# A change to a kernel

A Trainium2 kernel in raw Bass. Each change is traced through the code before it is run; then its result is given, and at the end why.

## The inputs

The reference program's inputs, by name, type and shape:

~~~text
x: float32 [8, 2048, 128]
adj: float32 [2048, 2048]
L0_gnn_Theta1: float32 [640, 128]
L0_gnn_bias: float32 [128]
L1_gnn_w: float32 [128, 128]
L1_gnn_a_src: float32 [128]
L1_gnn_a_dst: float32 [128]
~~~

## The kernel

This version passes the check below. Parts that the changes do not touch are left out, as marked.

~~~python
import concourse.bass as bass
from concourse import mybir
from contextlib import ExitStack
F32 = mybir.dt.float32
F32R = mybir.dt.float32r
BF16 = mybir.dt.bfloat16
I32 = mybir.dt.int32
ALU = mybir.AluOpType
ACT = mybir.ActivationFunctionType
AX = mybir.AxisListType
RMAX = bass.bass_isa.ReduceOp.max
P = 128
B, N, D = 8, 2048, 128
HB = B // 2
W = HB * D
NT = N // P
Q = 4
KQ = NT // Q
# ... lines 19 to 26 left out
GB = HB - 1
SPAN = 64.0
FAR = 1e30
DMA = 16
def wait_alone(eng, sem, value, passed):
    eng.wait_ge(sem, value)
    eng.sem_inc(passed, 1)
def wait(eng, sem, value):
    if not isinstance(value, int) or value > 0:
        eng.wait_ge(sem, value)
TILES = 8
CHUNKS = 2 * TILES
MT = 4
PRODUCTS = 14
LAST = PRODUCTS * CHUNKS
RAW = ((0, 0), (0, 1), (0, 0), (1, 1), (1, 1), (1, 0), (0, 1), (0, 0), (0, 1), None, None, (1, 1), None, None)
SUMS = {2: 0, 3: 1, 5: 2, 6: 3}
# ... lines 44 to 53 stand in the diff
         dict(Z11=3, Z21=1, Z12=0, Z22=2, R12=5, R11=4, R22=3, R21=1))
ADDS = (0, 1, 1, 2, 1, 2, 1)
CLOSING = (1, 4, 5, 6)
LAST_STORES = ((0, 2), (2, 4), (4, 5), (5, 6))
JOBS = 2 * NT
FEW = {9: (4, 0, 1, 2, 3, 0, 1, 2), 12: (4, 0, 1, 2, 3, 4, 0, 1), 13: (2, 3, 4, 0, 1, 2, 3, 4)}
def job_place(j):
    if j < NT:
        return 0, j
    return 1, (j - NT) // 2 + TILES * ((j - NT) % 2)
def project_slot(j):
    return j - 2
def done_slot(n, m):
    return n * CHUNKS + TILES * (m // MT + 1)
def closing_place(i):
    m = i % TILES
    return ((0, m), (0, TILES + m), (1, TILES + m), (1, m))[i // TILES % 4]
def closing_slot(i):
# ... lines 72 to 74 left out
    return done_slot(7 * (group // 4) + CLOSING[group % 4], m) + m % MT
# ... lines 76 to 89 left out
def acc_bank(n, m):
    if n < 2:
        return m % MT
    if n in FEW:
        return FEW[n][m]
    return (bank_turn(n, m) + MT) % 8
def acc_before(n, m):
    bank = acc_bank(n, m)
    for turn in range(bank_turn(n, m) - 1, -1, -1):
        if acc_bank(*divmod(turn, TILES)) == bank:
# ... lines 100 to 104 left out
def layers(nc, wide, ident, part_stored, x, adj, theta, bias, gw, a_src, a_dst, z_dram, s_dram, mt_dram, x1_dram, g_dram, ds_dram, pad_dram, out):
    ctx = ExitStack()
    with ctx:
        def sb(name, shape, dt=F32):
            return ctx.enter_context(nc.sbuf_tensor(name, shape, dt))
        def sem(name):
            return ctx.enter_context(nc.semaphore(name))
        with nc.sbuf_tensor("blocks", [P, 6, TILES, W], F32) as blocks:
# ... lines 113 to 115 left out
        scaled = sb("scaled", [P, NT, D])
        x1_t = sb("x1_t", [P, 2, NT, D])
        with nc.sbuf_tensor("parts", [P, TILES, 2, W], F32R) as parts:
# ... lines 119 to 121 left out
        a_hi = sb("a_hi", [P, Q, KQ, P], F32R)
        a_lo = sb("a_lo", [P, Q, KQ, P], F32R)
        xt = sb("xt", [P, 4, HB, D])
        h = sb("h", [P, 2, W])
        ht = sb("ht", [P, 2, W])
        zin = sb("zin", [P, 2, W])
        z_st = sb("z_st", [P, 2, 2, W])
        with nc.sbuf_tensor("h_hi", [P, 2, W], F32R) as h_hi, nc.sbuf_tensor("h_lo", [P, 2, W], F32R) as h_lo:
            pass
        g1 = sb("g1", [P, NT, GE])
        with nc.sbuf_tensor("mask", [P, Q, KQ * P], BF16) as mask, nc.sbuf_tensor("mask_t", [P, Q, KQ * P], BF16) as mask_t:
            pass
        g0 = sb("g0", [P, NT, GE])
        with nc.sbuf_tensor("t_hi", [P, 2, D], F32R) as t_hi, nc.sbuf_tensor("t_lo", [P, 2, D], F32R) as t_lo:
# ... lines 136 to 139 left out
        t_cat = sb("t_cat", [P, 3, D])
        bias_b = sb("bias_b", [P, D])
        w_ext = sb("w_ext", [P, D + 2])
        bst = sb("bst", [P, 4, HB, 6])
        mv = sb("mv", [P, 4, HB, 2])
        sd = sb("sd", [P, 4, HB])
        rstd = sb("rstd", [P, 4, HB])
        nmr = sb("nmr", [P, 4, HB])
        eps_t = sb("eps_t", [P, 1])
        eps_root = sb("eps_root", [P, 1])
        dm = sb("dm", [P, 2, 7])
        span = sb("span", [P, 2])
        rq = sb("rq", [P, 2, 2, NT])
        rden = sb("rden", [P, NT])
        top = sb("top", [2, 1])
        top_diag = sb("top_diag", [2, 2])
# ... lines 156 to 161 stand in the diff
        x1 = [x1_t[:, e] for e in range(2)]
# ... lines 163 to 168 stand in the diff
        w_t = ds_keep[:, :, :, :].rearrange("p k b t -> p (k b t)")
# ... lines 170 to 175 stand in the diff
        set_up = sem("set_up")
        w_done = sem("w_done")
        x_in = [sem(f"x_in{k}") for k in range(4)]
        bn_done = sem("bn_done")
        var_ready = sem("var_ready")
        sd_ready = sem("sd_ready")
        rstd_done = sem("rstd_done")
        norm_ready = sem("norm_ready")
        h_ready = sem("h_ready")
        transposed = sem("transposed")
        ht_ready = sem("ht_ready")
        ht_hi_ready = sem("ht_hi_ready")
        ht_lo_ready = sem("ht_lo_ready")
        projected = sem("projected")
        z2_ready = sem("z2_ready")
        z1_staged = sem("z1_staged")
# ... lines 192 to 200 left out
        second_in = [sem(f"second_in{q}") for q in range(Q)]
        sum_ready = sem("sum_ready")
        sum_out = [sem(f"sum_out{q}") for q in range(Q)]
# ... lines 204 to 217 left out
        mask_ready = sem("mask_ready")
        mask_turned = [sem(f"mask_turned{q}") for q in range(Q)]
        mask_out = [sem(f"mask_out{q}") for q in range(Q)]
# ... lines 221 to 260 left out
        def acc(n, m):
            return ps[:, acc_bank(n, m), :]
        def await_tile(eng, n, m):
            if m % MT < MT - 1:
                eng.wait_ge(tile_done, (2 * n + m // MT) * (MT - 1) + m % MT + 1)
            else:
                eng.wait_ge(chunk_used, done_slot(n, m))
        def c_bank(v):
            return PS_TC if c_slot(v) + 5 < LAST - 1 else PS_G[0]
        def mask_place(c):
            n, r = divmod(c, CHUNKS)
            i, j = MASK_BLOCK[MASKS[n]]
            return TILES * i + MT * (r // TILES), (TILES * j + r % TILES) * P
        def mask_count(c):
            n, r = divmod(c, CHUNKS)
            return MASKS[n] * CHUNKS + r + 1
# ... lines 277 to 279 left out
        def slot_uses(order, c):
            return order * (CHUNKS // Q) + c % CHUNKS // Q + 1
        block = ctx.enter_context(nc.Block())
        @block.sync
        def _(sp):
            def load_x(j):
                s = j % 4
                if j >= 4:
                    sp.wait_ge(h_ready, j - 3)
                if j < JOBS:
                    half, t = job_place(j)
                else:
                    half, t = closing_place(j)
                    if j < JOBS + 4:
                        sp.wait_ge(sum_ready, len(SUMS) * CHUNKS)
                    else:
                        sp.wait_ge(x1_out[s], (j - JOBS) // 4 * DMA)
                    if j == JOBS + TILES:
                        sp.wait_ge(mask_ready, len(MASKS) * CHUNKS)
                sp.dma_start(xt[:, s], x_v[half, t]).then_inc(x_in[s], DMA)
            def load_chunk(c):
                n, r = divmod(c, CHUNKS)
                q = c % Q
                u = c % RAW_RING
                if c >= RAW_RING:
                    before = c - RAW_RING
                    sp.wait_ge(split_ready, before + 1)
                    if before // CHUNKS in SUMS:
                        sp.wait_ge(sum_out[before % Q], slot_uses(SUMS[before // CHUNKS], before) * DMA)
                    if before // CHUNKS in MASKS and before // CHUNKS != APART:
                        sp.wait_ge(mask_ready, mask_count(before))
                if n in STORED:
                    sp.wait_ge(sum_out[q], slot_uses(STORED[n], c) * DMA)
                    sp.dma_start(a_raw[:, u, :], s_dram[STORED[n], r]).then_inc(a_in[u], DMA)
                    if n == APART:
                        if r < Q:
                            sp.wait_ge(h_ready, JOBS + TILES)
                            sp.wait_ge(x1_out[q], TILES // 4 * DMA)
                        else:
                            sp.wait_ge(mask_ready, mask_count(c - Q))
                        sp.dma_start(second[:, q, :], adjacency(MASK_BLOCK[MASKS[n]], r)).then_inc(second_in[q], DMA)
                    return
                sp.dma_start(a_raw[:, u, :], adjacency(RAW[n], r)).then_inc(a_in[u], DMA)
                if n not in SUMS:
                    return
                if n == 2 and r < Q:
                    sp.wait_ge(h_ready, JOBS - 3 + q)
                if n in SECOND_RAW:
                    sp.dma_start(second[:, q, :], adjacency(SECOND_RAW[n], r)).then_inc(second_in[q], DMA)
                else:
                    sp.wait_ge(sum_out[q], slot_uses(SECOND_SUM[n], c) * DMA)
                    sp.dma_start(second[:, q, :], s_dram[SECOND_SUM[n], r]).then_inc(second_in[q], DMA)
            def store_sum(c):
                n, r = divmod(c, CHUNKS)
                sp.wait_ge(sum_ready, sum_count(c))
                sp.dma_start(s_dram[SUMS[n], r], a_raw[:, c % RAW_RING, :]).then_inc(sum_out[c % Q], DMA)
            def turn_mask(c):
                q = c % Q
                uses = slot_uses(MASKS[c // CHUNKS], c)
# ... lines 339 to 341 left out
                sp.dma_start_transpose(mask_t[:, q, :].rearrange("c (k p) -> c k p", k=KQ),
                                       mask[:, q, :]).then_inc(mask_turned[q], DMA)
            def store_mask(c):
                q = c % Q
                w, column = mask_place(c)
                sp.wait_ge(mask_turned[q], slot_uses(MASKS[c // CHUNKS], c) * DMA)
# ... lines 348 to 357 left out
            def load_mt(t):
                k = t // NW
                if t % NW == 0:
                    for q in range(Q):
                        sp.wait_ge(mask_out[q], slot_uses(len(MASKS) - 1, CHUNKS - 1) * DMA)
                    if k == 0:
                        sp.wait_ge(part_ready, 13 * TILES)
                    elif k == 1:
                        sp.wait_ge(x1_ready, 2 * TILES)
                    elif k == 2:
                        sp.wait_ge(part_ready, 14 * TILES)
                    else:
                        sp.wait_ge(x1_ready, 3 * TILES)
                sp.dma_start(mt[:, t, :], mt_dram[t]).then_inc(mt_in[k], DMA)
            def load_gs(half, k, e):
                sp.dma_start(g[e], g_v[half, k]).then_inc(g_in[e], DMA)
                sp.dma_start(s_b[e], s_v[half, k].partition_broadcast(P)).then_inc(s_in[e], DMA)
            def load(half, k, e, seq):
                sp.wait_ge(batch_out, (half * HB + k) + 1)
# ... lines 377 to 392 stand in the diff
                        load_x(j)
                if 0 <= c - 3 < LAST and (c - 3) // CHUNKS in SUMS:
                    store_sum(c - 3)
                if 0 <= c - 3 < LAST and (c - 3) // CHUNKS in MASKS:
                    turn_mask(c - 3)
                if 0 <= c - 5 < LAST and (c - 5) // CHUNKS in MASKS:
                    store_mask(c - 5)
                if Q <= c < LAST:
                    load_chunk(c)
                for i in range(2 * JOBS):
                    if closing_slot(i) == c - 5:
                        load_z(i)
                for v in range(JOBS):
                    if x_slot(v) == c - 7:
                        load_x(JOBS + v)
                for t in range(NT):
# ... lines 409 to 414 left out
                if c == 218:
                    sp.wait_ge(ds_out, DMA)
                    sp.dma_start(s_b[0], s_v[0, 0].partition_broadcast(P)).then_inc(s_in[0], DMA)
                if c == 230:
                    sp.wait_ge(split_ready, LAST)
# ... lines 420 to 437 left out
        def _(pool):
            def make_mask(c):
                n, q = c // CHUNKS, c % Q
                uses = slot_uses(MASKS[n], c)
# ... lines 442 to 449 left out
                nc.gpsimd.tensor_scalar(mask[:, q, :], a, 0.0, None, ALU.is_gt).then_inc(mask_ready, 1)
            def make_sum(c):
                n, q = c // CHUNKS, c % Q
# ... lines 453 to 463 left out
            def first_high(c):
                pool.wait_ge(a_in[c % RAW_RING], (c // RAW_RING + 1) * DMA)
                nc.gpsimd.tensor_copy(a_hi[:, c % Q].rearrange("p k c -> p (k c)"),
                                      a_raw[:, c % RAW_RING, :]).then_inc(first_hi, 1)
            def high_h(j):
                pool.wait_ge(ht_ready, j + 1)
# ... lines 470 to 472 left out
            def store_z(j):
                half, t = job_place(j)
                e = j % 2
                pool.wait_ge(z1_staged, j + 1)
# ... lines 477 to 482 left out
                pool.wait_ge(x1_ready, v + 1)
                pool.dma_start(x1_dram[half, t], xt[:, s].rearrange("p b f -> p (b f)")).then_inc(x1_out[s], DMA)
            def store_c(v):
                half, t = closing_place(v)
                e = v % 2
                pool.wait_ge(g_staged, v + 1)
                if v == NT:
                    pool.wait_ge(ds_turned, 1)
                nc.gpsimd.tensor_copy(ds_keep[:, :, :, t].rearrange("p k b -> p b k"), g_st[e][:, :, D:GE]).then_inc(ds_kept, 1)
                pool.dma_start(g_dram[half, t], g_st[e].rearrange("p b c -> p (b c)")).then_inc(g_out[e], DMA)
            def store_ds(half):
                pool.wait_ge(ds_staged, half + 1)
                pool.dma_start(ds_dram[half], ds_row[:, :]).then_inc(ds_out, DMA)
            def reduce_max(b, e):
                wait_alone(pool, own_max, b * 2 + 2, passed)
                nc.gpsimd.partition_all_reduce(dm[:, e, 2:4], dm[:, e, 0:2], P, RMAX).then_inc(all_max, 1)
# ... lines 499 to 505 stand in the diff
            high_h(1)
            make_mask(1)
            first_high(2)
            make_mask(2)
            high_h(2)
            store_z(0)
            for c in range(3, 6):
                make_mask(c)
            for s in range(1, LAST + NT):
                for j in range(JOBS):
                    if project_slot(j) == s:
                        high_h(j)
                for j in range(JOBS):
                    if project_slot(j) == s - 2:
                        store_z(j)
                if 0 <= s + 5 < LAST and (s + 5) // CHUNKS in MASKS:
                    make_mask(s + 5)
                if 0 <= s + 5 < LAST and (s + 5) // CHUNKS in SUMS:
# ... lines 524 to 551 left out
        def _(act):
            def high(c):
                n, q = c // CHUNKS, c % Q
                if n in SUMS:
                    act.wait_ge(sum_ready, sum_count(c))
                else:
                    act.wait_ge(a_in[c % RAW_RING], (c // RAW_RING + 1) * DMA)
                if c >= Q:
                    act.wait_ge(chunk_used, c - Q + 1)
                nc.scalar.activation(a_hi[:, q].rearrange("p k c -> p (k c)"), a_raw[:, c % RAW_RING, :],
                                     ACT.Copy).then_inc(hi_ready, 1)
            def copy_product(n, m):
                await_tile(act, n, m)
                nc.scalar.activation(home(n, "R12")[:, m, :], acc(n, m), ACT.Copy).then_inc(copied, 1)
            def deviation(j):
                s = j % 4
                act.wait_ge(var_ready, j + 1)
                nc.scalar.activation(sd[:, s, :], mv[:, s, :, 1], ACT.Sqrt, bias=eps_t[:, :]).then_inc(sd_ready, 1)
            def normalise(j):
# ... lines 571 to 574 left out
                for b in range(HB):
                    done = nc.scalar.activation(h[:, j % 2, D * b:D * (b + 1)], xt[:, s, b, :], ACT.Relu,
                                                bias=nmr[:, s, b:b + 1], scale=rstd[:, s, b:b + 1])
                done.then_inc(h_ready, 1)
            def copy_ht(j, bank):
# ... lines 580 to 582 left out
                nc.scalar.activation(ht[:, j % 2, :], ps[:, bank, :], ACT.Copy).then_inc(ht_ready, 1)
            def keep_z2(j):
# ... lines 585 to 587 left out
                nc.scalar.activation(tile.rearrange("p (a b f) -> p a b f", a=2, b=2), z21[:, :, :, 0, :], ACT.Copy).then_inc(z2_ready, 1)
            def stage_z1(j):
# ... lines 590 to 593 left out
                nc.scalar.activation(z_st[:, e, 0, :].rearrange("p (a b f) -> p a b f", a=2, b=2), z21[:, :, :, 1, :], ACT.Copy).then_inc(z1_staged, 1)
            def high_part(n, k):
                if n < 2:
                    act.wait_ge(z2_ready, TILES * n + k + 1)
                elif n == 6:
                    act.wait_ge(z2_ready, JOBS)
                elif n == 7:
                    act.wait_ge(closed, closing_index(1, k) + 1)
                elif n == 8:
                    act.wait_ge(closed, closing_index(4, k) + 1)
                elif n == 13:
# ... lines 605 to 610 left out
            def stage_g(v):
# ... lines 612 to 619 left out
                nc.scalar.activation(g_st[e][:, 0:GB, :].rearrange("p b c -> p (b c)"), ps[:, PS_G[0], 0:GB * GE], ACT.Copy)
                nc.scalar.activation(g_st[e][:, GB, :], ps[:, PS_G[1], 0:GE], ACT.Copy).then_inc(g_staged, 1)
            def stage_ds(half, bank):
# ... lines 623 to 625 left out
                nc.scalar.activation(ds_row[:, :], ps[:, bank, 0:P], ACT.Copy).then_inc(ds_staged, 1)
            def factor(i, e):
                b = i * 2 + e
                act.wait_ge(guard, b * 3 + 3)
                nc.scalar.activation(rq[:, e, 0, :], g[e][:, :, D], ACT.Exp, bias=dm[:, e, 5:6], scale=1 - SLOPE).then_inc(r_done, 1)
                nc.scalar.activation(rq[:, e, 1, :], g[e][:, :, D], ACT.Exp, bias=dm[:, e, 6:7], scale=SLOPE).then_inc(r_done, 1)
                act.wait_ge(r_done, b * 2 + 2)
                nc.scalar.activation(g[e][:, :, D], g[e][:, :, D], ACT.Exp, bias=dm[:, e, 6:7],
                                     scale=SLOPE).then_inc(factors, 1)
                act.wait_ge(clipped, b + 1)
                nc.scalar.activation(s_b[e], s_b[e], ACT.Exp, bias=dm[:, e, 5:6],
                                     scale=SLOPE - 1).then_inc(t_ready, 1)
            act.sem_inc(bank_free, NB + 1)
            act.wait_ge(set_up, 1)
# ... lines 640 to 643 left out
            copy_ht(0, PS_T)
            normalise(1)
            deviation(2)
            keep_z2(0)
            copy_ht(1, PS_T)
            high_part(0, 0)
            stage_z1(0)
            normalise(2)
            deviation(3)
            copy_ht(2, PS_T)
            keep_z2(1)
            stage_z1(1)
            high_part(0, 1)
            normalise(3)
            deviation(4)
            high(3)
# ... lines 660 to 671 stand in the diff
                for j in range(JOBS):
# ... lines 673 to 678 stand in the diff
                for v in range(JOBS):
                    if c_slot(v) == s - 7:
                        stage_g(v)
                for v in range(JOBS):
                    if c_slot(v) == s - 6:
                        copy_ht(JOBS + v, c_bank(v))
                for j in range(JOBS):
                    if project_slot(j) == s + 2:
                        normalise(j)
                for j in range(JOBS):
                    if project_slot(j) == s + 3:
                        deviation(j)
                for n in range(1, PRODUCTS):
                    for k in range(TILES):
                        if parts_slot(n, k) == s:
                            high_part(n, k)
# ... lines 695 to 707 left out
            def divide(i, e):
                b = i * 2 + e
                act.wait_ge(batch_out, b + 2)
                for k in range(NB):
                    act.wait_ge(inv_done, b * NB + (k + 1))
                    for t in range(k * PER, min(NT, (k + 1) * PER)):
                        col = GC * (t - k * PER)
                        last = nc.scalar.activation(scaled[:, t, :], ps[:, k, col:col + D], ACT.Copy, scale=rden[:, t:t + 1])
# ... lines 716 to 727 left out
        def _(dve):
            def low(c):
                q = c % Q
                if c < FIRST:
                    dve.wait_ge(first_hi, c + 1)
                else:
                    dve.wait_ge(hi_ready, c - FIRST + 1)
                nc.vector.tensor_tensor(a_lo[:, q].rearrange("p k c -> p (k c)"), a_raw[:, c % RAW_RING, :],
                                        a_hi[:, q].rearrange("p k c -> p (k c)").bitcast(F32),
                                        ALU.subtract).then_inc(split_ready, 1)
# ... lines 738 to 745 left out
            def turn_factor(n, k):
                z11, z21, z12, z22 = (home(n, name)[:, k, :] for name in ("Z11", "Z21", "Z12", "Z22"))
                p = n % 7
                if p == 2:
                    if n == 2:
                        dve.wait_ge(z2_ready, NT + 2 * k + 2)
# ... lines 752 to 754 left out
                else:
# ... lines 756 to 759 left out
                    elif p == 4:
# ... lines 761 to 764 left out
            def add_product(n, m):
# ... lines 766 to 774 left out
                elif p == 2:
                    dve.wait_ge(turned, (n // 7 * 4 + 1) * TILES + m + 1)
                    nc.vector.tensor_tensor(r22, bank, r12, ALU.add).then_inc(added, 1)
                elif p == 4:
                    dve.wait_ge(part_ready, TILES * n + m + 1)
                    nc.vector.tensor_tensor(r21, r22, bank, ALU.subtract).then_inc(added, 1)
                elif p == 6:
                    nc.vector.tensor_tensor(r12, bank, r12, ALU.add).then_inc(added, 1)
                else:
                    nc.vector.tensor_tensor(r22, bank, r22, ALU.add).then_inc(added, 1)
                    nc.vector.tensor_tensor(r12, bank, r12, ALU.add).then_inc(added, 1)
            def stats(j):
                s = j % 4
                for b in range(HB):
                    last = nc.vector.bn_stats(bst[:, s, b, :], xt[:, s, b, :])
                last.then_inc(bn_done, 1)
                dve.wait_ge(bn_done, j + 1)
                for b in range(HB):
                    last = nc.vector.bn_aggr(mv[:, s, b, :], bst[:, s, b, :])
                last.then_inc(var_ready, 1)
            def stats_a(j):
# ... lines 796 to 802 stand in the diff
                nc.vector.tensor_tensor(t_cat[:, 2, :], th[:, 0, :], t_cat[:, 0, :], ALU.subtract).then_inc(set_up, 1)
                dve.wait_ge(set_up, 4)
                nc.vector.tensor_scalar(t_cat[:, 0, :], t_cat[:, 0, :], 2.0, None, ALU.mult).then_inc(set_up, 1)
                dve.wait_ge(set_up, 5)
                nc.vector.tensor_copy(t_hi[:, :, :], t_cat[:, 0:2, :]).then_inc(set_up, 1)
                dve.wait_ge(set_up, 6)
                nc.vector.tensor_tensor(t_lo[:, :, :], t_cat[:, 0:2, :], t_hi[:, :, :].bitcast(F32),
                                        ALU.subtract).then_inc(set_up, 1)
            def norms(j):
                s = j % 4
                dve.wait_ge(sd_ready, j + 1)
                nc.vector.reciprocal(rstd[:, s, :], sd[:, s, :]).then_inc(rstd_done, 1)
                dve.wait_ge(rstd_done, j + 1)
                nc.vector.scalar_tensor_tensor(nmr[:, s, :], mv[:, s, :, 0], -1.0, rstd[:, s, :],
                                               ALU.mult, ALU.mult).then_inc(norm_ready, 1)
# ... lines 818 to 823 stand in the diff
                nc.vector.tensor_tensor(z_st[:, e, 1, :].rearrange("p (b f) -> p b f", b=HB), z0,
                                        bias_b[:, :].unsqueeze(1).broadcast_to([P, HB, D]), ALU.add).then_inc(z0_staged, 1)
            def residual(v):
                j = JOBS + v
                s = j % 4
                group, m = divmod(j, TILES)
                n = 7 + CLOSING[group % 4]
                tile = home(n, ("R11", "R21", "R22", "R12")[group % 4])[:, m, :]
                dve.wait_ge(closed, j + 1)
                dve.wait_ge(x_in[s], (j // 4 + 1) * DMA)
                xs = xt[:, s].rearrange("p b f -> p (b f)")
                nc.vector.scalar_tensor_tensor(xs, tile, 0.0, xs, ALU.max, ALU.add).then_inc(x1_ready, 1)
                dve.wait_ge(x1_ready, v + 1)
                stats(j)
            def own(i, e):
                dve.wait_ge(g_in[e], i * DMA + DMA)
                nc.vector.reduce_max(dm[:, e, 0:1], g[e][:, :, D], AX.X).then_inc(own_max, 1)
                nc.vector.tensor_reduce(dm[:, e, 1:2], g[e][:, :, D], AX.X, ALU.min, negate=True).then_inc(own_max, 1)
            def top_of_all():
                dve.wait_ge(own_turned, 1)
                nc.vector.reduce_max(top[:, :], ps[0:2, PS_TC, 0:P], AX.X).then_inc(top_ready, 1)
                dve.wait_ge(top_ready, 2)
                nc.vector.tensor_scalar(top_diag[:, :], ident[0:2, 0:2], top[:, 0:1], None, ALU.mult).then_inc(top_ready, 1)
            def keep_top():
                dve.wait_ge(top_spread, 1)
                nc.vector.tensor_copy(dm[:, 0, 2:4], ps[:, PS_TC, 0:2]).then_inc(all_max, 1)
# ... lines 850 to 873 left out
            def finish(i, e, last):
                b = i * 2 + e
                dve.wait_ge(x1_in[e], i * DMA + DMA)
                def add(k):
                    dve.wait_ge(bank_free, b * NB + (NB + k + 2))
                    tiles = slice(k * PER, min(NT, (k + 1) * PER))
                    nc.vector.tensor_tensor(x1[e][:, tiles], scaled[:, tiles, :], x1[e][:, tiles], ALU.add).then_inc(part_out, 1)
                for k in range(NB):
# ... lines 882 to 886 left out
                    nc.vector.reciprocal(rden[:, first:first + n],
                                         ps[:, k, 0:n * GC].rearrange("p (n c) -> p n c", n=n)[:, :, D]).then_inc(inv_done, 1)
# ... lines 889 to 892 left out
                else:
                    dve.wait_ge(bank_free, b * NB + (2 * NB + 1))
                    nc.vector.tensor_tensor(x1[e], scaled[:, :, :], x1[e], ALU.add).then_inc(batch_out, 1)
# ... lines 896 to 912 left out
            nc.vector.memset(eps_t[:, :], EPS).then_inc(set_up, 1)
            nc.vector.memset(ident[:, :], 0.0).then_inc(ident_ready, 1)
# ... lines 915 to 919 left out
            dve.wait_ge(ramp_ready, 6)
            nc.vector.transpose(ramp[:, 1, :], ramp[:, 0, :]).then_inc(ramp_ready, 1)
            dve.wait_ge(ramp_ready, 7)
            nc.vector.tensor_scalar(ramp[:, 2, :], ramp[:, 0, :], ramp[:, 1, 0:1], None, ALU.is_equal).then_inc(ramp_ready, 1)
            dve.wait_ge(ramp_ready, 8)
            dve.wait_ge(ident_ready, 1)
            for q in range(P // 32):
                rows = slice(32 * q, 32 * (q + 1))
                nc.vector.tensor_copy(ident[rows, rows], ramp[rows, 2, :]).then_inc(ident_ready, 1)
            stats_a(0)
            norms(0)
            stats_a(1)
            sum_thetas()
            norms(1)
            low_h(0)
            stats_a(2)
# ... lines 936 to 943 stand in the diff
            norms(3)
            low_h(2)
            low_part(0, 1)
            stats_a(4)
            low(2)
            norms(4)
            stats_a(5)
# ... lines 951 to 956 stand in the diff
                            add_product(n, m)
                for j in range(JOBS):
                    if project_slot(j) == s + 2:
                        norms(j)
# ... lines 961 to 974 stand in the diff
                            low_part(n, k)
                for n in range(PRODUCTS):
                    for k in range(TILES):
                        if 2 <= n % 7 <= 5 and turn_slot(n, k) == s:
                            turn_factor(n, k)
# ... lines 980 to 991 stand in the diff
                if s == 212:
                    own(0, 0)
                if s == 213:
                    top_of_all()
                if s == 215:
                    keep_top()
                    clip(0, 0)
                if s == 218:
                    scale(0, 0)
                if s in (219, 221):
                    u = s // 2 - 109
                    dve.wait_ge(chunk_used, LAST - TILES + 2 * u + 2)
                    weights(0, 0, 0, range(u, u + 1))
                if s == LAST:
                    dve.wait_ge(chunk_used, LAST)
                if LAST <= s < LAST + NT - 2:
                    jj, u = divmod(s - LAST + 2, NW)
# ... lines 1009 to 1015 left out
                if s >= LAST + NT - 2:
                    u = s - (LAST + NT - 2)
# ... lines 1018 to 1031 left out
            nc.vector.tensor_scalar(wide[:, :], span[:, 1:2], SPAN, None, ALU.is_gt)
        @block.tensor
        def _(pe):
            def transposes(j, bank):
# ... lines 1036 to 1040 left out
                if j > 0:
                    pe.wait_ge(ht_ready, j)
                if bank == PS_G[0]:
                    pe.wait_ge(g_staged, j - JOBS)
                for b in range(HB):
                    last = nc.tensor.transpose(ps[:, bank, D * b:D * (b + 1)], h[:, j % 2, D * b:D * (b + 1)], ident[:, :])
                last.then_inc(transposed, 1)
            def project_a(j):
                pe.wait_ge(ht_ready, j + 1)
                if j > 0:
                    pe.wait_ge(z0_staged, j)
                else:
                    pe.wait_ge(set_up, 4)
                for b in range(HB):
                    nc.tensor.matmul(ps[:, PS_Z0, D * b:D * (b + 1)], ht[:, j % 2, D * b:D * (b + 1)], t_cat[:, 2, :],
                                     start=True, stop=True)
                pe.wait_ge(ht_lo_ready, j + 1)
                if j > 0:
                    pe.wait_ge(z2_ready, j)
                    pe.wait_ge(z1_staged, j)
                else:
                    pe.wait_ge(set_up, 7)
                hi_t, lo_t = (t[:, :, :].rearrange("p t f -> p (t f)") for t in (t_hi, t_lo))
                for b in range(HB):
                    z = ps[:, PS_Z2 + b // 2, 2 * D * (b % 2):2 * D * (b % 2 + 1)]
# ... lines 1066 to 1070 left out
            def project_c(v):
                j = JOBS + v
                pe.wait_ge(ht_ready, j + 1)
                if v >= 1:
                    pe.wait_ge(g_staged, v)
                for b in range(HB):
                    col = GE * (b % GB)
                    last = nc.tensor.matmul(ps[:, PS_G[b // GB], col:col + GE], ht[:, j % 2, D * b:D * (b + 1)], w_ext[:, :],
                                            start=True, stop=True)
                last.then_inc(projected, 1)
            def turn_ds(half, bank):
                pe.wait_ge(ds_kept, (half + 1) * NT)
                if half:
                    pe.wait_ge(g_staged, JOBS)
                else:
                    pe.wait_ge(ht_ready, JOBS + 18)
                nc.tensor.transpose(ps[:, bank, 0:P], ds_keep[:, :, :, :].rearrange("p k b t -> p (k b t)"),
                                    ident[:, :]).then_inc(ds_turned, 1)
            def open_bank(n, m):
                before = acc_before(n, m)
                if n == 10 and m == 1:
                    pe.wait_ge(ht_ready, JOBS + TILES)
# ... lines 1093 to 1103 stand in the diff
                elif before[0] % 7 == 0:
                    pe.wait_ge(copied, before[0] // 7 * TILES + before[1] + 1)
                else:
                    pe.wait_ge(added, added_count(*before))
            def chunk(c):
                n, r = divmod(c, CHUNKS)
                mg, k = divmod(r, TILES)
                q = c % Q
                pe.wait_ge(split_ready, c + 1)
                if mg == 0:
                    pe.wait_ge(part_ready, TILES * n + k + 1)
                hi, lo = parts[:, k, 0, :], parts[:, k, 1, :]
                for mm in range(MT):
                    m = MT * mg + mm
                    if k == 0:
                        open_bank(n, m)
                    nc.tensor.matmul(acc(n, m), a_hi[:, q, mm, :], hi, start=k == 0, stop=False)
                    nc.tensor.matmul(acc(n, m), a_hi[:, q, mm, :], lo, start=False, stop=False)
                    last = nc.tensor.matmul(acc(n, m), a_lo[:, q, mm, :], hi, start=False, stop=k == TILES - 1)
                    if k == TILES - 1 and mm < MT - 1:
                        last.then_inc(tile_done, 1)
                last.then_inc(chunk_used, 1)
            def group(b, e, jj, first=False, final=False, slots=range(NW), fresh=False):
                for u in slots:
                    pe.wait_ge(w_ready, b * NT + jj * NW + (u + 1))
                    for t in range(NT):
                        opens = first and u == 0 and t % PER == 0
                        if opens and fresh and t // PER < NB - 1:
                            pe.wait_ge(added, added_count(PRODUCTS - 1, MT - 1 + t // PER))
                        if opens:
                            pe.wait_ge(bank_free, b * NB + (t // PER + 2))
                        col = GC * (t % PER)
                        last = nc.tensor.matmul(ps[:, t // PER, col:col + GC], wt[:, u, P * t:P * (t + 1)],
                                                g[e][:, jj * NW + u, 0:GC], start=opens, stop=True, skip_group_check=True)
                        if final and u == NW - 1 and t % PER == PER - 1:
# ... lines 1139 to 1149 stand in the diff
            transposes(3, PS_T)
            for s in range(1, LAST + NT):
                if s < LAST:
                    chunk(s)
                elif s >= LAST:
                    if s == LAST:
                        pe.wait_ge(g_scaled, 1)
                    if s == LAST + NT - 1:
                        turn_ds(1, PS_G[1])
                    jj, u = divmod(s - LAST, NW)
                    group(0, 0, jj, first=jj == 0, final=jj == NG - 1, slots=range(u, u + 1), fresh=s == LAST)
                for j in range(JOBS):
                    if project_slot(j) == s + 1:
                        transposes(j, PS_T)
                for j in range(JOBS):
                    if project_slot(j) == s:
                        project_a(j)
                for v in range(JOBS):
                    if c_slot(v) == s - 6:
                        project_c(v)
                if s == 209:
                    pe.wait_ge(ds_staged, 1)
                if s == 213:
                    pe.wait_ge(top_ready, 2)
                if s == 215:
                    pe.wait_ge(all_max, 1)
# ... lines 1176 to 1190 stand in the diff
                    pe.wait_ge(own_max, 2)
                    pe.wait_ge(ht_ready, JOBS + 20)
                    nc.tensor.transpose(ps[0:2, PS_TC, 0:P], dm[:, 0, 0:2], ident[:, :]).then_inc(own_turned, 1)
                if s == 214:
                    pe.wait_ge(top_ready, 3)
                    pe.wait_ge(ht_ready, JOBS + 21)
                    nc.tensor.matmul(ps[:, PS_TC, 0:2], ones, top_diag[:, :],
                                     start=True, stop=True).then_inc(top_spread, 1)
            def bank_by_bank(b, e, slots):
                for u in slots:
                    pe.wait_ge(w_ready, b * NT + (NG - 1) * NW + (u + 1))
                for t in range(NT):
                    col = GC * (t % PER)
                    for u in slots:
                        last = nc.tensor.matmul(ps[:, t // PER, col:col + GC], wt[:, u, P * t:P * (t + 1)],
                                                g[e][:, (NG - 1) * NW + u, 0:GC], start=False, stop=True,
# ... lines 1207 to 1225 left out
def layer1_wide(nc, wide, ident, part_stored, adj, x1_dram, g_dram, ds_dram, out):
    ctx = ExitStack()
    with ctx:
        def sb(name, shape, dt=F32):
            return ctx.enter_context(nc.sbuf_tensor(name, shape, dt))
        def sem(name):
            return ctx.enter_context(nc.semaphore(name))
# ... lines 1233 to 1242 left out
        ps = ctx.enter_context(nc.psum_tensor("wide_ps", [P, 8, 512], F32))
# ... lines 1244 to 1268 left out
        def _(sp):
            def batch(half, k):
                sp.wait_ge(part_stored, len(LAST_STORES) * DMA)
                sp.dma_start(g_all[:, :, :], g_v[half, k]).then_inc(batch_in, DMA)
                sp.dma_start(d_b[:, :], d_v[half, k].partition_broadcast(P)).then_inc(batch_in, DMA)
# ... lines 1274 to 1283 left out
        def _(act):
            def batch(half, k):
                with act.Fori(0, NT) as t:
                    n = (half * HB + k) * NT + t
                    act.wait_ge(score_step, n * STEPS + STEPS)
                    nc.scalar.activation(e[:, :], e[:, :], ACT.Exp, bias=neg[:, :]).then_inc(weights_made, 1)
            where_wide(act, batch)
        @block.vector
        def _(dve):
            def batch(half, k):
                with dve.Fori(0, NT) as t:
# ... lines 1295 to 1302 left out
                    step(3, nc.vector.tensor_scalar(am[:, :], am[:, :], 0.0, None, ALU.is_gt))
# ... lines 1304 to 1314 left out
                    nc.vector.tensor_copy(et[:, :, :].rearrange("p k c -> p (k c)"),
                                          ps[:, 0:NT // CH, :].rearrange("p a c -> p (a c)")).then_inc(copied, 1)
                    dve.wait_ge(products, n + 1)
                    dve.wait_ge(masked, n * 3 + 3)
                    nc.vector.scalar_tensor_tensor(x1[:, :], ps[:, NT // CH, 0:D], den[:, 1:2], x1[:, :],
# ... lines 1320 to 1322 left out
        def _(pe):
            def batch(half, k):
                with pe.Fori(0, NT) as t:
                    n = (half * HB + k) * NT + t
                    pe.wait_ge(masked, n * 3 + 1)
                    for j in range(NT):
                        last = nc.tensor.transpose(ps[:, j // CH, P * (j % CH):P * (j % CH + 1)], e[:, P * j:P * (j + 1)],
                                                   ident[:, :])
                    last.then_inc(turned, 1)
                    pe.wait_ge(copied, n + 1)
                    for j in range(NT):
                        last = nc.tensor.matmul(ps[:, NT // CH, 0:D], et[:, j, :], g_all[:, j, 0:D],
# ... lines 1335 to 1337 left out
def build(nc, x, adj, theta, bias, gw, a_src, a_dst, out):
    pad_dram = nc.dram_tensor("pad", (2, DMA, D), F32).ap()
    z_dram = nc.dram_tensor("z_scratch", (2, 2, NT, P, W), F32).ap()
    s_dram = nc.dram_tensor("sum_scratch", (len(SUMS), CHUNKS, P, KQ * P), F32).ap()
    mt_dram = nc.dram_tensor("mask_scratch", (NT, P, N), BF16).ap()
    x1_dram = nc.dram_tensor("x1_scratch", (2, NT, P, W), F32).ap()
    g_dram = nc.dram_tensor("g_scratch", (2, NT, P, HB * GE), F32).ap()
    ds_dram = nc.dram_tensor("ds_scratch", (2, 2 * HB * NT, P), F32).ap()
    with (nc.sbuf_tensor("wide", [P, 1], I32) as wide, nc.sbuf_tensor("ident", [P, P], F32) as ident,
          nc.semaphore("part_stored") as part_stored):
        layers(nc, wide, ident, part_stored, x, adj, theta, bias, gw, a_src, a_dst, z_dram, s_dram, mt_dram, x1_dram, g_dram, ds_dram, pad_dram, out)
        layer1_wide(nc, wide, ident, part_stored, adj, x1_dram, g_dram, ds_dram, out)
# ... lines 1350 to 1360 left out
~~~

## The check

Each version is built for the chip and then run in the instruction-level simulator with its race detector on. The run must end, and the outputs must be finite and agree with the reference within bounds. A version can fail by a data race, a semaphore race, a deadlock, NaN or inf, wrong values, a read of memory that it has not written, or a refusal by the build. The simulator fills memory that was never written with NaN and refuses most reads of bytes that still belong to an earlier tile.

## Change 1, to the kernel above

~~~diff
--- before.py
+++ after.py
@@ -44,10 +44,11 @@
 STORED = {9: 0, 10: 1, 12: 2, 13: 3}
 SECOND_RAW = {2: (1, 0), 5: (1, 1)}
 SECOND_SUM = {3: 0, 6: 1}
-MASKS = {0: 0, 1: 1, 4: 2, 10: 3}
-MASK_BLOCK = ((0, 0), (0, 1), (1, 1), (1, 0))
+MASKS = {0: 0, 4: 1, 8: 2, 10: 3}
+MASK_BLOCK = ((0, 0), (1, 1), (0, 1), (1, 0))
 APART = 10
 FIRST = 3
+WARM = 14
 RAW_RING = 6
 CLOSE_LATE = 98
 HOMES = (dict(Z11=2, Z21=1, Z12=5, Z22=4, R12=0, R11=3, R22=2, R21=1),
@@ -156,6 +157,7 @@
         ps = ctx.enter_context(nc.psum_tensor("ps", [P, 8, 512], F32))
         PS_T, PS_Z2, PS_Z1, PS_Z0 = 4, 5, 6, 7
         PS_TC, PS_G = 5, (6, 7)
+        PS_W = 3
         z21 = ps[:, PS_Z2:PS_Z2 + 2, :].rearrange("p a (b t f) -> p a b t f", b=2, t=2)
         second = xt[:, :, :, :].rearrange("p s b f -> p s (b f)")
         s_b = [s_b0[:, :], a_raw[:, 0:Q, :].rearrange("p q c -> p (q c)")]
@@ -163,6 +165,7 @@
         g = [g0[:, :, :], g1[:, :, :]]
         z_flat = z_st[:, :, :, :].rearrange("p e a w -> p (e a w)")
         g_st = [g_st0[:, :, :], z_flat[:, 0:HB * GE].rearrange("p (b c) -> p b c", b=HB)]
+        zeros = scaled[:, 0:W // D, :].rearrange("p t f -> p (t f)")
         pad = t_cat[0:DMA, 0, :]
         ones = t_cat[0:2, 1, :]
         th = z_flat[:, 0:5 * D].rearrange("p (m d) -> p m d", m=5)
@@ -170,6 +173,8 @@
         a_cols = rden[:, 0:2]
         ramp = z_flat[:, 5 * D:5 * D + 3 * 32].rearrange("p (s f) -> p s f", s=3)
         theta_in = sem("theta_in")
+        bias_in = sem("bias_in")
+        zeros_ready = sem("zeros_ready")
         ramp_ready = sem("ramp_ready")
         w_in = sem("w_in")
         ident_ready = sem("ident_ready")
@@ -377,16 +382,19 @@
                 load_gs(half, k, e)
                 sp.wait_ge(stored[e], seq * DMA + DMA)
                 sp.dma_start(x1[e], x1_v[half, k]).then_inc(x1_in[e], DMA)
-            for j in range(4):
-                load_x(j)
-                if j == 2:
-                    sp.dma_start(th[:, :, :], theta.rearrange("(m f) o -> f m o", f=D)).then_inc(theta_in, DMA)
-                    sp.dma_start(bias_b[:, :], bias.partition_broadcast(P)).then_inc(theta_in, DMA)
-            for c in range(Q):
-                load_chunk(c)
+            load_x(0)
+            sp.dma_start(th[:, :, :], theta.rearrange("(m f) o -> f m o", f=D)).then_inc(theta_in, DMA)
+            load_x(1)
+            load_chunk(0)
+            sp.dma_start(bias_b[:, :], bias.partition_broadcast(P)).then_inc(bias_in, DMA)
+            load_x(2)
+            load_chunk(1)
             sp.dma_start(w_ext[:, 0:D], gw).then_inc(w_in, DMA)
             sp.dma_start(a_cols[:, 0:1], a_dst.rearrange("(f a) -> f a", a=1)).then_inc(w_in, DMA)
             sp.dma_start(a_cols[:, 1:2], a_src.rearrange("(f a) -> f a", a=1)).then_inc(w_in, DMA)
+            load_x(3)
+            load_chunk(2)
+            load_chunk(3)
             for c in range(3, LAST + 13):
                 for j in range(4, JOBS):
                     if project_slot(j) == c - 1:
@@ -499,7 +507,11 @@
             def store(b, e):
                 pool.wait_ge(batch_out, b + 3)
                 pool.dma_start(out_v[b], x1[e]).then_inc(stored[e], DMA)
+            nc.gpsimd.memset(zeros, 0.0).then_inc(zeros_ready, 1)
+            pool.wait_ge(zeros_ready, 1)
+            nc.gpsimd.tensor_scalar(mask[:, 0, :], zeros, 0.0, None, ALU.is_gt).then_inc(zeros_ready, 1)
             high_h(0)
+            pool.wait_ge(zeros_ready, 2)
             first_high(0)
             make_mask(0)
             first_high(1)
@@ -660,12 +672,6 @@
             normalise(4)
             deviation(5)
             for s in range(1, LAST + NT):
-                if s < LAST - 3:
-                    high(s + 3)
-                for n in (0, 7):
-                    for m in range(TILES):
-                        if done_slot(n, m) == s:
-                            copy_product(n, m)
                 for j in range(JOBS):
                     if project_slot(j) == s:
                         copy_ht(j, PS_T)
@@ -673,6 +679,12 @@
                     if project_slot(j) == s - 1:
                         keep_z2(j)
                         stage_z1(j)
+                if s < LAST - 3:
+                    high(s + 3)
+                for n in (0, 7):
+                    for m in range(TILES):
+                        if done_slot(n, m) == s:
+                            copy_product(n, m)
                 for k in range(TILES):
                     if parts_slot(0, k) == s:
                         high_part(0, k)
@@ -796,7 +808,7 @@
                 dve.wait_ge(x_in[j % 4], (j // 4 + 1) * DMA)
                 stats(j)
             def sum_thetas():
-                dve.wait_ge(theta_in, 2 * DMA)
+                dve.wait_ge(theta_in, DMA)
                 nc.vector.tensor_tensor(t_cat[:, 0, :], th[:, 2, :], th[:, 4, :], ALU.add).then_inc(set_up, 1)
                 nc.vector.tensor_tensor(t_cat[:, 1, :], th[:, 1, :], th[:, 3, :], ALU.add).then_inc(set_up, 1)
                 dve.wait_ge(set_up, 2)
@@ -818,6 +830,8 @@
             def stage_z0(j):
                 e = j % 2
                 dve.wait_ge(projected, j + 1)
+                if j == 0:
+                    dve.wait_ge(bias_in, DMA)
                 if j >= 2:
                     dve.wait_ge(z_out[1][e], j // 2 * DMA)
                 z0 = ps[:, PS_Z0, :].rearrange("p (b f) -> p b f", b=HB)
@@ -936,8 +950,12 @@
             low(0)
             stage_z0(0)
             norms(2)
+            dve.wait_ge(w_done, 1)
+            nc.vector.tensor_copy(w_t, ps[:, PS_W, 0:D]).then_inc(set_up, 1)
             low_h(1)
             low_part(0, 0)
+            dve.wait_ge(w_done, 2)
+            nc.vector.tensor_copy(w_ext[:, D:D + 2], ps[:, PS_W, 0:2]).then_inc(set_up, 1)
             stats_a(3)
             low(1)
             stage_z0(1)
@@ -951,6 +969,9 @@
             low(3)
             stats_a(6)
             for s in range(1, LAST + NT):
+                for j in range(JOBS):
+                    if project_slot(j) == s - 1:
+                        stage_z0(j)
                 for n in range(PRODUCTS):
                     for m in range(TILES):
                         if n % 7 and done_slot(n, m) == s:
@@ -961,14 +982,11 @@
                 for v in range(JOBS):
                     if c_slot(v) == s - 4:
                         norms(JOBS + v)
-                if s < LAST - 3:
-                    low(s + 3)
-                for j in range(JOBS):
-                    if project_slot(j) == s - 1:
-                        stage_z0(j)
                 for j in range(JOBS):
                     if project_slot(j) == s:
                         low_h(j)
+                if s < LAST - 3:
+                    low(s + 3)
                 for n in range(PRODUCTS):
                     for k in range(TILES):
                         if parts_slot(n, k) == s:
@@ -980,12 +998,6 @@
                 for j in range(JOBS):
                     if project_slot(j) == s + 4:
                         stats_a(j)
-                if s == 30:
-                    dve.wait_ge(w_done, 1)
-                    nc.vector.tensor_copy(w_t, ps[:, PS_T, 0:D]).then_inc(set_up, 1)
-                if s == 31:
-                    dve.wait_ge(w_done, 2)
-                    nc.vector.tensor_copy(w_ext[:, D:D + 2], ps[:, PS_Z2, 0:2]).then_inc(set_up, 1)
                 if s == 200:
                     dve.wait_ge(projected, JOBS)
                     nc.vector.memset(ones, 1.0).then_inc(top_ready, 1)
@@ -1093,11 +1105,10 @@
                 elif n == 10 and m == 2:
                     pe.wait_ge(g_staged, TILES)
                 if before is None:
-                    if n == 2 and m == 0:
-                        pe.wait_ge(set_up, 8)
+                    if n == 0 and acc_bank(n, m) == PS_W:
+                        pe.wait_ge(set_up, 9)
                     elif n == 2 and m == 1:
-                        pe.wait_ge(set_up, 9)
-                    elif n == 2 and m == 2:
+                        pe.wait_ge(z2_ready, JOBS)
                         pe.wait_ge(z1_staged, JOBS)
                     elif n == 2 and m == 3:
                         pe.wait_ge(z0_staged, JOBS)
@@ -1139,11 +1150,18 @@
                             last.then_inc(bank_done, 1)
                     last.then_inc(w_used, 1)
             pe.sem_inc(w_used, NW)
+            pe.wait_ge(zeros_ready, 1)
+            for _ in range(WARM):
+                nc.tensor.matmul(ps[:, PS_W, 0:P], zeros[:, 0:P], zeros[:, 0:P], start=True, stop=True)
             pe.wait_ge(ident_ready, 5)
             transposes(0, PS_T)
             project_a(0)
             transposes(1, PS_T)
+            pe.wait_ge(w_in, 3 * DMA)
+            nc.tensor.transpose(ps[:, PS_W, 0:D], w_ext[:, 0:D], ident[:, :]).then_inc(w_done, 1)
             project_a(1)
+            pe.wait_ge(set_up, 8)
+            nc.tensor.matmul(ps[:, PS_W, 0:2], w_t, a_cols, start=True, stop=True).then_inc(w_done, 1)
             transposes(2, PS_T)
             chunk(0)
             project_a(2)
@@ -1176,15 +1194,6 @@
                 for v in range(JOBS):
                     if c_slot(v) == s - 5:
                         transposes(JOBS + v, c_bank(v))
-                if s == 29:
-                    pe.wait_ge(w_in, 3 * DMA)
-                    pe.wait_ge(ht_ready, JOBS)
-                    nc.tensor.transpose(ps[:, PS_T, 0:D], w_ext[:, 0:D], ident[:, :]).then_inc(w_done, 1)
-                if s == 30:
-                    pe.wait_ge(set_up, 8)
-                    pe.wait_ge(z2_ready, JOBS)
-                    pe.wait_ge(z1_staged, JOBS)
-                    nc.tensor.matmul(ps[:, PS_Z2, 0:2], w_t, a_cols, start=True, stop=True).then_inc(w_done, 1)
                 if s == 208:
                     turn_ds(0, PS_TC)
                 if s == 212:
~~~

### Trace

1. The hunks in order.
- Constants: `MASKS` becomes {0:0, 4:1, 8:2, 10:3}, `MASK_BLOCK` is reordered, `WARM = 14` is new.
- `PS_W = 3` names a PSUM bank. `zeros` names the first four tiles of `scaled`. `bias_in` and `zeros_ready` are new semaphores.
- SP start: loads interleaved, bias moved to `bias_in`.
- Pool start: a memset of `zeros` and a throwaway compare into `mask[:, 0, :]`.
- ACT loop: `copy_ht`, `keep_z2` and `stage_z1` move ahead of `high` and `copy_product`.
- DVE: `theta_in` wait lowered, `bias_in` wait added, w copies moved to the start, `stage_z0` and `low_h` moved ahead of `low`.
- PE: `open_bank` waits changed, warm matmuls added, w transpose and product moved to bank 3 at the start.

2. Masks. Does each product still multiply by the block that its mask names? `RAW[0]`=(0,0), `RAW[4]`=(1,1), `RAW[8]`=(0,1), and product 10 reads `MASK_BLOCK[3]`=(1,0). All four blocks appear once. Product 8 is in neither SUMS nor STORED, so its raw chunk is in `a_raw`. Ring reuse: chunk 134 overwrites chunk 128's slot and `load_chunk` waits `mask_ready` >= 2*16+0+1 = 33. Counts follow the order 0, 4, 8, 10, so they stay monotone. `len(MASKS)` is still 4, so the wait of 64 stands.

3. Does the later mask meet `g0`, which sits on freed mask space? Product 10's masks were already there until about slot 175, and product 8 ends before that. Pool makes mask 143 at s = 138; SP loads chunk 143 at c = 143 after a wait on `mask_ready` for chunk 137, made at s = 132. No loop of waits follows. The inner lines of `make_mask` and `turn_mask` are left out and take `uses` from `slot_uses(MASKS[n], c)`, which gives 1..4, 5..8, 9..12, 13..16.

4. `zeros`. `blocks` is released before `scaled` is allocated, so `scaled` may lie at block 0. `zeros` is 4*128*4 = 2048 bytes, which would be block 0, tile 0. Who writes it next? The printed homes give product 0 `R12=0`, written by `copy_product(0, 0)` at s = 8; Z homes there are 2, 1, 5, 4. That ACT write waits `tile_done` from PE, after the warm matmuls in PE order. Pool's read ends before `pool.wait_ge(zeros_ready, 2)`, then `first_high(0)`, then `low(0)`, `split_ready`, chunk 0. The chain covers both readers.

5. Pool operands: fp32 SBUF in, BF16 SBUF out, 2048/… the widths need checking: `zeros` has W = 512 columns and `mask[:, 0, :]` has KQ*P = 4*128 = 512. They match. The real `make_mask(0)` writes the same bytes after the wait for 2, so the write order holds even across Q7 cores.

6. Warm matmuls: [128,128] fp32 into bank 3, each `start=True`, after `zeros_ready` 1. The memset completes first. The second increment depends on the first, so the wait has only one meaning. Next, bank 3's transpose is a PE write in PE order.

7. `set_up` counts: eps 1, t_cat 2, 3, 4, doubling 5, t_hi 6, t_lo 7, w_t copy 8, w_ext copy 9. PE waits 8 before the product, so the transpose result has been read before bank 3 is overwritten, and `w_t` is written before it is read. `w_done` 1 and 2 gate the DVE reads. `a_cols` and `w_ext` arrive under `w_in` 48, which PE waits for; SP has no wait in its first loads.

8. Chunk 0 opens banks 0, 1, 2, 3. For m = 3, `acc_bank(0, 3) == PS_W` and `before is None` give a wait of `set_up` 9, so the DVE read of bank 3 has ended. For m = 7 `before` is (0, 3) and `copied` guards it.

9. Does the start deadlock? PE: transposes 0, project 0, transposes 1, w transpose, project 1, wait 8, product. DVE: low 0, stage_z0(0), norms 2, wait `w_done` 1, copy, low_h(1), low_part(0,0), wait `w_done` 2. Project 1 needs `ht_lo_ready` 2, which low_h(1) gives before the second wait, plus `z1_staged` 1, which ACT gives before normalise(2). ACT's normalise(2) needs norms(2), before the first wait. deviation(3) needs stats_a(3), after the second, yet ACT has by then issued all that project 1 needs. The chain runs through.

10. Removed waits. At s = 29 PE waited `ht_ready` JOBS before bank 4. Product 2, m = 0 opens bank 4 = `PS_T` at s = 32 with no new wait. Does ACT's `copy_ht(31)` still read it? `project_slot(31)` = 29, so PE's `project_a(31)` at s = 29 has waited `ht_ready` 32. Closed there. Banks 5 and 6: m = 1 now waits `z2_ready` and `z1_staged` 32, and m = 2 follows in PE order. Bank 7 keeps `z0_staged` 32.

11. ACT reorder, s = 1: `copy_ht(3)` needs transposes(3), the PE prologue; `keep_z2(2)` needs project 2, after chunk 0; then `high(4)` needs `chunk_used` 1. Chunk 0 needs only prologue work. Middle, s = 8: `copy_ht(10)` needs PE's transposes at s = 7; `keep_z2(9)` needs project 9 at s = 7; chunk 8 then waits for `copied`, which ACT reaches afterwards. At s = 31, `keep_z2(31)` was at s = 30, so only `high` remains.

12. DVE reorder, s = 1: `stage_z0(2)` needs project 2, which needs chunk 0. `low_h(3)` needs Pool's `high_h(3)`, after mask 5, after SP's chunk 5 load; chunks 4 and 5 need no split wait. `low(4)` comes later and nothing above needs it. General s: `high_h` follows mask s+4, whose load waits for split s-1, given at DVE's iteration s-5. At s = 16 the adds come after `stage_z0(17)`, whose project was at PE's s = 15.

13. Bias and theta. `bias_in` 16 is awaited at j = 0 before the first add; later jobs follow on DVE. `th` now has its own semaphore of exactly 16, and its 640 columns of `z_flat` end where `ramp` begins. Other users of `theta_in` in left-out lines cannot be checked.

14. Nothing found breaks. The riskiest access is the reuse of bank 3, closed by `pe.wait_ge(set_up, 9)` before m = 3; next is bank 4 without its own wait, closed by `project_a(31)`. The remaining doubt lies in left-out mask and store lines. The forecast is a pass.

Verdict before the run: it passes the check (chance of passing: 83 in 100).

### Result

The version passed the check. It also gave the right result on a Trainium2 chip.

## Why change 1 passed

A near version failed with a data race:

~~~text
RaceCondition: Single-core race (core 0)
WRITE(mask) without proper synchronization with prior op WRITE(mask) which is Pool instruction #7, but this WRITE is only synchronized with Pool instructions through #5.
Prior Instruction I-1745 :  PL TensorScalarPtr wait:S[zeros_ready]>=1 out=[dt.bfloat16@mask_set:[[2048, 128], [1, 512]]] in=[dt.float32@scaled_set:[[2048, 128], [1, 512]], 0] op0=AluOpType.is_gt reverse0=False op1=AluOpType.bypass reverse1=False apply_transpose=False is_tensor_scalar_addr=False is_scalar_tensor_tensor=False is_tensor_tensor_scan=False negate_second_output=False  update:S[zeros_ready]++1
[cut]
~~~

From that version to this one:

~~~diff
--- before.py
+++ after.py
@@ -512,4 +512,5 @@
             nc.gpsimd.tensor_scalar(mask[:, 0, :], zeros, 0.0, None, ALU.is_gt).then_inc(zeros_ready, 1)
             high_h(0)
+            pool.wait_ge(zeros_ready, 2)
             first_high(0)
             make_mask(0)
~~~

The place that could most easily have broken is the new throwaway compare on Pool. `nc.gpsimd.tensor_scalar(mask[:, 0, :], zeros, ...)` writes the bytes that `make_mask(0)` writes again shortly afterwards. The kernel before the change had no such first write. Here `pool.wait_ge(zeros_ready, 2)` stands between them. The count reaches 2 only when the compare completes, since the memset gives 1.

The near version lacks exactly that wait. Its message names the compare as the prior op: Pool, `wait:S[zeros_ready]>=1`, `scaled_set` in, bfloat16 out, instruction #7. It says the later WRITE(mask) is synchronized only through #5. The later instruction is cut off and is likely the one in `make_mask(0)`.

The rule comes from the message: a write must be synchronized with the earlier Pool write to the same bytes, by a wait that covers it or an explicit drain, and program order is not enough. The Trainium skill's GPSIMD engine reference says consecutive Pool instructions are no barrier between different cores, but that each core finishes its own share first. Both writes start at partition 0, so on a chip the same core likely orders them; the near version on a chip is not run.

Bank 3 is kept right by `pe.wait_ge(set_up, 8)` before the product and `pe.wait_ge(set_up, 9)` before the accumulator opens. Bank 4 is covered by `project_a(31)`, which waits for `ht_ready` 32.

The trace in hindsight. The forecast was right. Step 5 decided it: it saw that `make_mask(0)` rewrites the same bytes and that the wait for 2 orders the writes, which is the near version's fault.

Step 12 is false in "At s = 16 the adds come after `stage_z0(17)`". Adds run only where `n % 7` is nonzero, and `done_slot(1, 0)` is 24. At s = 16 only `copy_product(0, 4)` to `copy_product(0, 7)` run, on ACT. The first adds, at s = 24, follow `stage_z0(25)`, projected at s = 23. Its "General s: `high_h` follows mask s+4" holds only up to s = 11, since product 1 no longer has masks; this does not change the forecast.

Step 4 guessed where `scaled` lies. Steps 3 and 13 rested partly on left-out lines. The pass settles, for the simulator, the mask lines and other uses of `theta_in`.

To carry over. When a throwaway Pool instruction is added that writes a buffer a later Pool instruction writes again, check for a wait on the first one's completion count between them, because this race detector does not accept Pool program order.
